# First full version of a pre-norm GNN layer in raw Bass: layernorm and node tables, sorted-edge check with fallback sort, one-hot expand and segment-sum loop, final projection

A Trainium2 kernel in raw Bass, reviewed for correctness before it was run.

## The reference

~~~python
import numpy as np
import jax
import jax.numpy as jnp
def _softmax(x, axis=-1):
    return jax.nn.softmax(x, axis=axis)
def _gelu(x):
    return jax.nn.gelu(x, approximate=True)
def _silu(x):
    return jax.nn.silu(x)
def _sigmoid(x):
    return jax.nn.sigmoid(x)
def _layernorm(x, axis=-1, eps=1e-05):
    m = jnp.mean(x, axis=axis, keepdims=True)
    v = jnp.var(x, axis=axis, keepdims=True)
    return (x - m) / jnp.sqrt(v + eps)
def _scatter_add(tgt, idx, src, axis=0):
    return tgt.at[idx].add(src)
def _segment_sum(src, seg, n):
    return jax.ops.segment_sum(src, seg, n)
kernel_name = 'mk_gnn_preln_d1_gnn_r8_8e445e'
def setup_inputs(seed: int=0):
    np.random.seed(seed)
    _w = jnp.asarray
    def _rec_inputs():
        import jax
        import jax.numpy as jnp
        _gk = jax.random.key(seed)
        x = -0.000202 + 1 * jax.random.normal(jax.random.fold_in(_gk, 1), (12500, 64), jnp.float32)
        src = jax.random.randint(jax.random.fold_in(_gk, 2), (400000,), 0, 12500, jnp.int32)
        dst = jnp.minimum((12500 * jax.random.uniform(jax.random.fold_in(_gk, 3), (400000,)) ** 2.0).astype(jnp.int32), 99999)
        _o = jnp.argsort(dst, stable=True)
        src = src[_o]
        dst = dst[_o]
        edge_weight1 = -0.000414295 + 0.999828 * jax.random.normal(jax.random.fold_in(_gk, 12), (400000, 1), jnp.float32)
        return (x, src, dst, edge_weight1)
    x, src, dst, edge_weight1 = _rec_inputs()
    def _L0_gnn_setup():
        import jax, jax.numpy as jnp
        import numpy as np
        N_NODES = 12500
        N_EDGES = 200000
        IN_FEATS = 64
        OUT_FEATS = 64
        EDGE_FEATS = 1
        key = jax.random.key(seed)
        ks = jax.random.split(key, 6)
        h = jax.random.normal(ks[0], (N_NODES, IN_FEATS), dtype=jnp.float32)
        e = jax.random.normal(ks[1], (N_EDGES, EDGE_FEATS), dtype=jnp.float32)
        src = jax.random.randint(ks[2], (N_EDGES,), 0, N_NODES, dtype=jnp.int32)
        dst = jax.random.randint(ks[3], (N_EDGES,), 0, N_NODES, dtype=jnp.int32)
        cat_dim = 2 * IN_FEATS + EDGE_FEATS
        W1 = jax.random.normal(ks[4], (cat_dim, OUT_FEATS), dtype=jnp.float32) / np.sqrt(cat_dim)
        b1 = jnp.zeros((OUT_FEATS,), dtype=jnp.float32)
        W2 = jax.random.normal(ks[5], (OUT_FEATS, OUT_FEATS), dtype=jnp.float32) / np.sqrt(OUT_FEATS)
        b2 = jnp.zeros((OUT_FEATS,), dtype=jnp.float32)
        return {'h': h, 'e': e, 'src': src, 'dst': dst, 'W1': W1, 'b1': b1, 'W2': W2, 'b2': b2}
    _L0_gnn_all = _L0_gnn_setup()
    _L0_gnn_in = {k: v for k, v in _L0_gnn_all.items() if k in ('W1', 'b1', 'W2', 'b2')}
    del _L0_gnn_all
    return {'x': x, 'src': src, 'dst': dst, 'edge_weight1': edge_weight1, 'L0_gnn_W1': _L0_gnn_in['W1'], 'L0_gnn_b1': _L0_gnn_in['b1'], 'L0_gnn_W2': _L0_gnn_in['W2'], 'L0_gnn_b2': _L0_gnn_in['b2']}
def reference(x, src, dst, edge_weight1, L0_gnn_W1, L0_gnn_b1, L0_gnn_W2, L0_gnn_b2):
    import jax
    import jax.numpy as jnp
    def _L0_gnn_ref(h, e, src, dst, W1, b1, W2, b2):
        import jax, jax.numpy as jnp
        import numpy as np
        N_NODES = 12500
        N_EDGES = 200000
        IN_FEATS = 64
        OUT_FEATS = 64
        EDGE_FEATS = 1
        x = jnp.concatenate([h[src], h[dst], e], axis=1)
        m = jax.nn.relu(x @ W1 + b1) @ W2 + b2
        h_new = jax.ops.segment_sum(m, dst, num_segments=h.shape[0])
        return h_new
    h = jnp.maximum(_layernorm(x, axis=-1), 0.0)
    x = x + _L0_gnn_ref(h, edge_weight1, src, dst, L0_gnn_W1, L0_gnn_b1, L0_gnn_W2, L0_gnn_b2)
    return x
_drawn_inputs = setup_inputs
def setup_inputs(seed=0):
    import zlib
    import numpy as np
    out = dict(_drawn_inputs(seed))
    spreads = {'L0_gnn_b1': (0.0, 0.1), 'L0_gnn_b2': (0.0, 0.1)}
    factors = {'edge_weight1': 4.986}
    for name, (base, spread) in spreads.items():
        noise = np.random.default_rng([zlib.crc32(name.encode()), seed]).standard_normal(out[name].shape)
        drawn = base * np.exp(spread * noise) if base else spread * noise
        out[name] = jnp.asarray(drawn.astype(out[name].dtype))
    for name, factor in factors.items():
        out[name] = (out[name] * factor).astype(out[name].dtype)
    return out
~~~

## The kernel

A first version; none has passed the check yet.

The kernel splits the first edge layer into a per-node table for the source, gathered by indirect DMA, and a per-node table for the destination, expanded by one-hot matmuls over 128-node windows. Edges sorted by destination go through in tiles of 128. Each tile visits the window of its first edge, and 97 extra visits cover the tiles that cross a window boundary. Values that pass through bf16 matmuls are split into three bf16 parts to keep fp32 accuracy, and a column of ones counts degrees for the second bias. A device-side check selects a counting sort only when the destinations are not sorted.

~~~python
import concourse.bass as bass
from concourse import mybir
from contextlib import ExitStack
def preln_gnn_layer(nc, x, src_cols, dst_cols, edge_cols, dst_flat, w1, b1, w2, b2, consts, out,
                    NODES, EDGES):
    fp32, bf16, i32 = mybir.dt.float32, mybir.dt.bfloat16, mybir.dt.int32
    ALU, ACT, AX = mybir.AluOpType, mybir.ActivationFunctionType, mybir.AxisListType
    ds = bass.ds
    P = 128
    F = 64
    TILES = EDGES // P
    WINDOWS = -(-NODES // P)
    TAIL = NODES - (WINDOWS - 1) * P
    EXTRA = WINDOWS - 1
    VISITS = TILES + EXTRA
    G = 6
    SLOTS = 3
    BATCHES = VISITS // G
    TURNS = BATCHES // SLOTS
    assert TILES * P == EDGES and BATCHES * G == VISITS and TURNS * SLOTS == BATCHES
    COLS = VISITS + G
    GROUP = 8
    GROUPS = -(-WINDOWS // GROUP)
    EPS = 1e-5
    FAR = float(1 << 20)
    CHECK_P = 125
    CHECK_N = EDGES // CHECK_P
    assert CHECK_P * CHECK_N == EDGES and WINDOWS % 2 == 0
    SORT_SLOTS = 5
    SORT_TURNS = TILES // SORT_SLOTS
    assert SORT_SLOTS * SORT_TURNS == TILES
    def group_windows(g):
        return min(GROUP, WINDOWS - g * GROUP)
    a_table = nc.dram_tensor("a_table", (WINDOWS * P, F), fp32).ap()
    sorted_src = nc.dram_tensor("sorted_src", (EDGES, 1), i32).ap()
    sorted_dst = nc.dram_tensor("sorted_dst", (EDGES, 1), i32).ap()
    sorted_edge = nc.dram_tensor("sorted_edge", (EDGES, 1), fp32).ap()
    a_rows = a_table.rearrange("(w p) f -> p w f", p=P)
    with ExitStack() as ctx:
        def sb(name, shape, dt):
            return ctx.enter_context(nc.sbuf_tensor(name, shape, dt))
        def pb(name, shape, dt):
            return ctx.enter_context(nc.psum_tensor(name, shape, dt))
        def sem(name):
            return ctx.enter_context(nc.semaphore(name))
        cst = sb("cst", [P, 3 * P + 1], fp32)
        ident = cst[:, 0:P]
        iota = cst[:, P:2 * P]
        before = cst[:, 2 * P:3 * P]
        next_first = cst[:, 3 * P:3 * P + 1]
        ones = sb("ones", [P, P], fp32)
        ident_bf = sb("ident_bf", [P, P], bf16)
        eps_col = sb("eps_col", [P, 1], fp32)
        w1a = sb("w1a", [P, P], fp32)
        w1b = sb("w1b", [P, P], fp32)
        w2d = sb("w2d", [P, P], fp32)
        we_rows = sb("we_rows", [P, F], fp32)
        b1_rows = sb("b1_rows", [P, F], fp32)
        b2_rows = sb("b2_rows", [P, F], fp32)
        x_sb = sb("x_sb", [P, WINDOWS, F], fp32)
        src_sb = sb("src_sb", [P, COLS], i32)
        dst_sb = sb("dst_sb", [P, COLS], i32)
        edge_sb = sb("edge_sb", [P, COLS], fp32)
        base_sb = sb("base_sb", [P, COLS], i32)
        rel_sb = sb("rel_sb", [P, COLS], fp32)
        win_row = sb("win_row", [1, G + COLS], i32)
        acc = sb("acc", [P, WINDOWS, F + 1], fp32)
        b_table = sb("b_table", [P, WINDOWS, 3, F], bf16)
        stat = sb("stat", [P, 5, WINDOWS], fp32)
        viol = sb("viol", [P, 1], fp32)
        flag = sb("flag", [1, 1], i32)
        counts = sb("counts", [P, 1], fp32)
        diag = sb("diag", [P, EXTRA], fp32)
        extra_tile = sb("extra_tile", [1, EXTRA], i32)
        extra_base = sb("extra_base", [P, EXTRA], fp32)
        idx = sb("idx", [P, SLOTS, G], i32)
        a_edge = sb("a_edge", [P, SLOTS, G, F], fp32)
        loop_buf = sb("loop_buf", [P, 3, SLOTS * G * F], fp32)
        ew, pre, rest = (loop_buf[:, n, :].rearrange("p (s g f) -> p s g f", s=SLOTS, g=G) for n in range(3))
        a_stage = a_edge[:, :, :, :].rearrange("p s g f -> p (s g f)")[:, 0:2 * GROUP * F].rearrange("p (s n) -> p s n", s=2)
        square = loop_buf[:, 0, 0:2 * GROUP * F].rearrange("p (s n) -> p s n", s=2)
        b_rest = loop_buf[:, 1:3, :].rearrange("p a n -> p (a n)")[:, 0:3 * GROUP * F].rearrange("p (s n) -> p s n", s=3)
        onehot = sb("onehot", [P, SLOTS, G, P], bf16)
        onehot_t = sb("onehot_t", [P, SLOTS, G, P], bf16)
        r_hi = sb("r_hi", [P, SLOTS, G, F + 1], bf16)
        r_mid = sb("r_mid", [P, SLOTS, G, F], bf16)
        r_lo = sb("r_lo", [P, SLOTS, G, F], bf16)
        check_a = acc[:, :, :].rearrange("p w f -> p (w f)")[0:CHECK_P, 0:CHECK_N + 1].bitcast(i32)
        check_b = b_table[:, :, :, :].rearrange("p w s f -> p (w s f)").bitcast(fp32)[0:CHECK_P, 0:CHECK_N]
        h_t = x_sb[:, :, :].rearrange("p w f -> p (w f)").rearrange("p (k n) -> p k n", n=P)
        sums = b_table[:, :, :, :].rearrange("p w s f -> p (w s f)").bitcast(fp32)[:, 0:WINDOWS * F]
        less = b_table[:, :, :, :].rearrange("p w s f -> p (w s f)").bitcast(fp32)
        bank = [pb(f"bank{i}", [P, 512], fp32) for i in range(7)]
        bank_t = [bank[s][:, 0:G * P // 2].bitcast(bf16).rearrange("p (g n) -> p g n", g=G) for s in range(3)]
        bank_b = [bank[3 + s][:, 0:G * F].rearrange("p (g f) -> p g f", g=G) for s in range(3)]
        bank_seg = bank[6][:, 0:G * (F + 1)].rearrange("p (g f) -> p g f", g=G)
        s_cst = sem("s_cst")
        s_setup = sem("s_setup")
        s_x = [sem(f"s_x{i}") for i in range(2)]
        s_x_again = sem("s_x_again")
        s_flat = sem("s_flat")
        s_src = sem("s_src")
        s_dst = sem("s_dst")
        s_edge = sem("s_edge")
        s_base = sem("s_base")
        s_viol = sem("s_viol")
        s_violsum = sem("s_violsum")
        s_flag = sem("s_flag")
        s_ln = sem("s_ln")
        s_sq = sem("s_sq")
        s_std = sem("s_std")
        s_h = sem("s_h")
        s_ht_ps = sem("s_ht_ps")
        s_ht = sem("s_ht")
        s_a_ps = sem("s_a_ps")
        s_a_sb = sem("s_a_sb")
        s_a_out = [sem(f"s_a_out{i}") for i in range(2)]
        s_b_ps = sem("s_b_ps")
        s_bfull = sem("s_bfull")
        s_bhi = sem("s_bhi")
        s_brest = sem("s_brest")
        s_bmid = sem("s_bmid")
        s_blo = sem("s_blo")
        s_prep = sem("s_prep")
        s_count = sem("s_count")
        s_count_ps = sem("s_count_ps")
        s_extra = sem("s_extra")
        s_tables = sem("s_tables")
        s_extra_cols = [sem(f"s_extra_cols{i}") for i in range(3)]
        s_idx = [sem(f"s_idx{i}") for i in range(SLOTS)]
        s_gather = [sem(f"s_gather{i}") for i in range(SLOTS)]
        s_oh = sem("s_oh")
        s_t = sem("s_t")
        s_oht = sem("s_oht")
        s_bx = sem("s_bx")
        s_ew = sem("s_ew")
        s_u = sem("s_u")
        s_pre = sem("s_pre")
        s_hi = sem("s_hi")
        s_rest = sem("s_rest")
        s_mid = sem("s_mid")
        s_lo = sem("s_lo")
        s_seg = sem("s_seg")
        s_acc = sem("s_acc")
        s_sums = sem("s_sums")
        s_ft_ps = sem("s_ft_ps")
        s_ft = sem("s_ft")
        s_f_ps = sem("s_f_ps")
        s_fin = sem("s_fin")
        s_fx = sem("s_fx")
        s_out = sem("s_out")
        q_less = sem("q_less")
        q_off_ps = sem("q_off_ps")
        q_off = sem("q_off")
        q_oh = sem("q_oh")
        q_rank = sem("q_rank")
        q_pos = sem("q_pos")
        q_vec = sem("q_vec")
        q_cols = sem("q_cols")
        q_out = [sem(f"q_out{i}") for i in range(SORT_SLOTS)]
        q_in = sem("q_in")
        q_win = sem("q_win")
        s_off = square[:, 0, 0:WINDOWS]
        s_hot = square[:, 0, P:P + WINDOWS]
        s_place = square[:, 0, 2 * P:2 * P + WINDOWS]
        s_pick = square[:, 0, 3 * P:3 * P + WINDOWS]
        s_winf = square[:, 1, 0:1]
        s_posf = square[:, 1, 1:2]
        s_posi = square[:, 1, 2:4].bitcast(i32)
        s_posm = square[:, 1, 4:6].bitcast(i32)
        s_posx = square[:, 1, 8:8 + SORT_SLOTS].bitcast(i32)
        s_col_src = square[:, 1, 16:16 + SORT_SLOTS].bitcast(i32)
        s_col_dst = square[:, 1, 24:24 + SORT_SLOTS].bitcast(i32)
        s_col_edge = square[:, 1, 32:32 + SORT_SLOTS]
        def pool_sort(pool):
            placed = pool.alloc_register("placed")
            pool.reg_mov(placed, 1)
            with pool.Fori(0, SORT_TURNS) as turn:
                for slot in range(SORT_SLOTS):
                    pool.wait_ge(q_cols, placed)
                    pool.reg_alu(placed, placed, 1, ALU.add)
                    where = s_posx[:, slot:slot + 1]
                    for table, col in ((sorted_src, s_col_src), (sorted_dst, s_col_dst), (sorted_edge, s_col_edge)):
                        pool.indirect_dma_start(table, bass.IndirectOffsetOnAxis(where, 0), col[:, slot:slot + 1], None).then_inc(q_out[slot], 16)
            for slot in range(SORT_SLOTS):
                pool.wait_ge(q_out[slot], 16 * 3 * SORT_TURNS)
            cols = "(p t) o -> p (t o)"
            pool.dma_start(base_sb[:, 0:TILES], sorted_dst.rearrange(cols, p=P)[0:1, :].to_broadcast([P, TILES])).then_inc(q_in, 16)
            pool.dma_start(dst_sb[:, 0:TILES], sorted_dst.rearrange(cols, p=P)).then_inc(q_in, 16)
            pool.dma_start(src_sb[:, 0:TILES], sorted_src.rearrange(cols, p=P)).then_inc(q_in, 16)
            pool.dma_start(edge_sb[:, 0:TILES], sorted_edge.rearrange(cols, p=P)).then_inc(q_in, 16)
        def vector_sort(dve):
            nc.vector.memset(s_place, 0.0).then_inc(q_less, 1)
            dve.wait_ge(q_less, 1)
            with dve.Fori(1, WINDOWS) as w:
                dve.wait_ge(q_less, w * 2 - 1)
                nc.vector.tensor_scalar(s_winf, iota[:, ds(w, 1)], float(P), None, ALU.mult).then_inc(q_less, 1)
                dve.wait_ge(q_less, w * 2)
                nc.vector.tensor_scalar(less[:, 0:TILES], dst_sb[:, 0:TILES], s_winf, 0.0, ALU.is_lt, ALU.add,
                                        accum_out=s_place[:, ds(w, 1)]).then_inc(q_less, 1)
            dve.wait_ge(q_off_ps, 1)
            nc.vector.tensor_copy(s_off, bank[5][:, 0:WINDOWS]).then_inc(q_vec, 1)
            dve.wait_ge(q_vec, 1)
            nc.vector.tensor_scalar(less[:, 0:TILES].bitcast(i32), dst_sb[:, 0:TILES], 7, None, ALU.arith_shift_right).then_inc(q_vec, 1)
            STEPS = 7
            def place_turn(turn, first):
                for slot in range(SORT_SLOTS):
                    tile = turn * SORT_SLOTS + slot
                    done = tile * STEPS + 2
                    dve.wait_ge(q_vec, done)
                    nc.vector.tensor_copy(s_winf, less[:, ds(tile, 1)].bitcast(i32)).then_inc(q_vec, 1)
                    dve.wait_ge(q_vec, done + 1)
                    nc.vector.tensor_scalar(s_hot, iota[:, 0:WINDOWS], s_winf, None, ALU.is_equal).then_inc(q_oh, 1)
                    dve.wait_ge(q_rank, tile + 1)
                    nc.vector.tensor_tensor(s_pick, s_off, bank[5][:, 0:WINDOWS], ALU.add).then_inc(q_vec, 1)
                    dve.wait_ge(q_vec, done + 2)
                    nc.vector.tensor_tensor(s_pick, s_pick, s_hot, ALU.mult).then_inc(q_vec, 1)
                    nc.vector.tensor_tensor(s_off, s_off, bank[5][:, P:P + WINDOWS], ALU.add)
                    dve.wait_ge(q_vec, done + 3)
                    nc.vector.tensor_reduce(s_posf, s_pick, AX.X, ALU.add).then_inc(q_vec, 1)
                    dve.wait_ge(q_vec, done + 4)
                    nc.vector.tensor_copy(s_posi[:, 0:1], s_posf).then_inc(q_vec, 1)
                    dve.wait_ge(q_vec, done + 5)
                    nc.vector.tensor_scalar(s_posi[:, 1:2], s_posi[:, 0:1], 7, None, ALU.arith_shift_right)
                    nc.vector.tensor_scalar(s_posm[:, 0:1], s_posi[:, 0:1], P - 1, None, ALU.bitwise_and).then_inc(q_vec, 1)
                    dve.wait_ge(q_vec, done + 6)
                    if not first:
                        dve.wait_ge(q_out[slot], turn * (16 * 3))
                    nc.vector.scalar_tensor_tensor(s_posx[:, slot:slot + 1], s_posm[:, 0:1], float(TILES), s_posi[:, 1:2], ALU.mult, ALU.add).then_inc(q_vec, 1)
                    nc.vector.tensor_copy(s_col_src[:, slot:slot + 1], src_sb[:, ds(tile, 1)])
                    nc.vector.tensor_copy(s_col_dst[:, slot:slot + 1], dst_sb[:, ds(tile, 1)])
                    dve.wait_ge(q_vec, done + 7)
                    nc.vector.tensor_copy(s_col_edge[:, slot:slot + 1], edge_sb[:, ds(tile, 1)]).then_inc(q_cols, 1)
            place_turn(0, True)
            with dve.Fori(1, SORT_TURNS) as turn:
                place_turn(turn, False)
            dve.wait_ge(q_in, 16 * 4)
        def tensor_sort(pe):
            pe.wait_ge(q_less, 2 * WINDOWS - 1)
            nc.tensor.matmul(bank[5][:, 0:WINDOWS], ones[:, :], s_place, start=True, stop=True).then_inc(q_off_ps, 1)
            pe.wait_ge(q_vec, 1)
            with pe.Fori(0, TILES) as tile:
                pe.wait_ge(q_oh, tile + 1)
                nc.tensor.matmul(bank[5][:, 0:WINDOWS], before, s_hot, start=True, stop=True)
                nc.tensor.matmul(bank[5][:, P:P + WINDOWS], ones[:, :], s_hot, start=True, stop=True).then_inc(q_rank, 1)
        def a_table_done(eng):
            for i in range(2):
                eng.wait_ge(s_a_out[i], 16 * len(range(i, GROUPS, 2)))
        block = ctx.enter_context(nc.Block())
        @block.sync
        def _(sp):
            sp.dma_start(cst[:, :], consts).then_inc(s_cst, 16)
            full = x[0:(WINDOWS - 1) * P, :].rearrange("(w p) f -> p w f", p=P)
            for g in range(GROUPS):
                n = group_windows(g)
                if g >= 2:
                    sp.wait_ge(s_x[g % 2], 16 * (g // 2))
                if g == GROUPS - 1:
                    sp.wait_ge(s_setup, 1)
                    if n > 1:
                        sp.dma_start(x_sb[:, g * GROUP:WINDOWS - 1, :], full[:, g * GROUP:WINDOWS - 1, :]).then_inc(s_x[g % 2], 16)
                    sp.dma_start(x_sb[0:TAIL, WINDOWS - 1, :], x[(WINDOWS - 1) * P:NODES, :]).then_inc(s_x[g % 2], 16)
                else:
                    sp.dma_start(x_sb[:, g * GROUP:g * GROUP + n, :], full[:, g * GROUP:g * GROUP + n, :]).then_inc(s_x[g % 2], 16)
            for g in range(GROUPS):
                n = group_windows(g)
                sp.wait_ge(s_a_sb, g + 1)
                sp.dma_start(a_rows[:, g * GROUP:g * GROUP + n, :],
                             a_stage[:, g % 2, 0:n * F].rearrange("p (w f) -> p w f", f=F)).then_inc(s_a_out[g % 2], 16)
            sp.wait_ge(s_extra, 1)
            sp.wait_ge(s_src, 16)
            sp.wait_ge(s_dst, 16)
            sp.wait_ge(s_edge, 16)
            with nc.allow_non_contiguous_dma("one column of four-byte values"):
                with sp.Fori(0, EXTRA) as v:
                    tile = sp.value_load(extra_tile[0:1, ds(v, 1)], min_val=0, max_val=TILES - 1)
                    for n, cols in enumerate((src_sb, dst_sb, edge_sb)):
                        sp.dma_start(cols[:, ds(v + TILES, 1)], cols[:, ds(tile, 1)]).then_inc(s_extra_cols[n], 16)
            for n in range(3):
                sp.wait_ge(s_extra_cols[n], 16 * EXTRA)
            sp.wait_ge(s_b_ps, GROUPS)
            sp.dma_start(x_sb[:, 0:WINDOWS - 1, :], full).then_inc(s_x_again, 16)
            sp.dma_start(x_sb[0:TAIL, WINDOWS - 1, :], x[(WINDOWS - 1) * P:NODES, :]).then_inc(s_x_again, 16)
            def load_indices(turn, slot):
                sp.dma_start(idx[:, slot, :], src_sb[:, ds((turn * SLOTS + slot) * G, G)]).then_inc(s_idx[slot], 16)
            for slot in range(SLOTS):
                load_indices(0, slot)
            with sp.Fori(1, TURNS) as turn:
                for slot in range(SLOTS):
                    sp.wait_ge(s_gather[slot], turn * (16 * G))
                    load_indices(turn, slot)
            for g in range(GROUPS):
                n = group_windows(g)
                sp.wait_ge(s_fin, g + 1)
                last = g == GROUPS - 1
                m = n - 1 if last else n
                if m:
                    sp.dma_start(out[g * GROUP * P:(g * GROUP + m) * P, :].rearrange("(w p) f -> p w f", p=P),
                                 x_sb[:, g * GROUP:g * GROUP + m, :]).then_inc(s_out, 16)
                if last:
                    sp.dma_start(out[(WINDOWS - 1) * P:NODES, :], x_sb[0:TAIL, WINDOWS - 1, :]).then_inc(s_out, 16)
            sp.wait_ge(s_out, 16 * (GROUPS + 1))
        @block.scalar
        def _(act):
            act.wait_ge(s_setup, 1)
            for k in range(2):
                act.dma_start(w1a[k * F:(k + 1) * F, k * F:(k + 1) * F], w1[0:F, :]).then_inc(s_cst, 16)
                act.dma_start(w1b[k * F:(k + 1) * F, k * F:(k + 1) * F], w1[F:2 * F, :]).then_inc(s_cst, 16)
                act.dma_start(w2d[k * F:(k + 1) * F, k * F:(k + 1) * F], w2).then_inc(s_cst, 16)
            act.dma_start(we_rows[:, :], w1[2 * F:2 * F + 1, :].partition_broadcast(P) if False else w1[2 * F:2 * F + 1, :].to_broadcast([P, F])).then_inc(s_cst, 16)
            act.dma_start(b1_rows[:, :], b1.unsqueeze(0).to_broadcast([P, F])).then_inc(s_cst, 16)
            act.dma_start(b2_rows[:, :], b2.unsqueeze(0).to_broadcast([P, F])).then_inc(s_cst, 16)
            rows = dst_flat.rearrange("(p n) -> p n", p=CHECK_P)
            act.dma_start(check_a[:, 0:CHECK_N], rows).then_inc(s_flat, 16)
            with nc.allow_non_contiguous_dma("one value a row"):
                act.dma_start(check_a[0:CHECK_P - 1, CHECK_N:CHECK_N + 1], rows[1:CHECK_P, 0:1]).then_inc(s_flat, 16)
            act.dma_start(base_sb[:, 0:TILES], dst_cols[0:1, :].to_broadcast([P, TILES])).then_inc(s_base, 16)
            act.dma_start(dst_sb[:, 0:TILES], dst_cols).then_inc(s_dst, 16)
            act.dma_start(src_sb[:, 0:TILES], src_cols).then_inc(s_src, 16)
            act.dma_start(edge_sb[:, 0:TILES], edge_cols).then_inc(s_edge, 16)
            for g in range(GROUPS):
                n = group_windows(g)
                w = slice(g * GROUP, g * GROUP + n)
                act.wait_ge(s_ln, 3 * g + 2 if False else 5 * g + 3)
                if g >= 2:
                    act.wait_ge(s_ln, 5 * (g - 2) + 4)
                nc.scalar.activation(square[:, g % 2, 0:n * F], x_sb[:, w, :].rearrange("p w f -> p (w f)"), ACT.Square).then_inc(s_sq, 1)
                act.wait_ge(s_ln, 5 * g + 4)
                nc.scalar.activation(stat[:, 3, w], stat[:, 2, w], ACT.Sqrt, bias=eps_col[:, :], scale=1.0 / F).then_inc(s_std, 1)
            for g in range(GROUPS):
                n = group_windows(g)
                act.wait_ge(s_ht_ps, g + 1)
                nc.scalar.copy(h_t[:, g * 4:g * 4 + n // 2, :].rearrange("p k n -> p (k n)"), bank[g % 2][:, 0:n * F]).then_inc(s_ht, 1)
                act.wait_ge(s_a_ps, g + 1)
                if g >= 2:
                    act.wait_ge(s_a_out[g % 2], 16 * (g // 2))
                nc.scalar.copy(a_stage[:, g % 2, 0:n * F], bank[2 + g % 2][:, 0:n * F]).then_inc(s_a_sb, 1)
            for g in range(GROUPS):
                n = group_windows(g)
                w = slice(g * GROUP, g * GROUP + n)
                act.wait_ge(s_bfull, g + 1)
                nc.scalar.copy(b_table[:, w, 0, :], b_rest[:, 0, 0:n * F].rearrange("p (w f) -> p w f", f=F)).then_inc(s_bhi, 1)
                act.wait_ge(s_brest, g + 1)
                nc.scalar.copy(b_table[:, w, 1, :], b_rest[:, 1, 0:n * F].rearrange("p (w f) -> p w f", f=F)).then_inc(s_bmid, 1)
            def one_hot_out(batch, slot):
                act.wait_ge(s_t, batch + 1)
                nc.scalar.copy(onehot_t[:, slot, :, :], bank_t[slot]).then_inc(s_oht, 1)
            act.wait_ge(s_tables, 1)
            one_hot_out(0, 0)
            with act.Fori(0, TURNS) as turn:
                for slot in range(SLOTS):
                    batch = turn * SLOTS + slot
                    act.wait_ge(s_pre, batch + 1)
                    nc.scalar.activation(r_hi[:, slot, :, 0:F], pre[:, slot, :, :], ACT.Relu).then_inc(s_hi, 1)
                    act.wait_ge(s_rest, batch + 1)
                    nc.scalar.copy(r_mid[:, slot, :, :], rest[:, slot, :, :]).then_inc(s_mid, 1)
                    one_hot_out(batch + 1, (slot + 1) % SLOTS)
            for g in range(GROUPS):
                n = group_windows(g)
                act.wait_ge(s_ft_ps, g + 1)
                nc.scalar.copy(sums[:, g * GROUP * F:(g * GROUP + n) * F], bank[g % 2][:, 0:n * F]).then_inc(s_ft, 1)
        @block.gpsimd
        def _(pool):
            pool.wait_ge(s_flag, 1)
            unsorted = pool.value_load(flag[0:1, 0:1], min_val=0, max_val=1)
            with pool.If(unsorted):
                pool_sort(pool)
            a_table_done(pool)
            used = pool.alloc_register("used")
            pool.reg_mov(used, 1)
            def gather(turn, slot, first):
                pool.wait_ge(s_idx[slot], (turn + 1) * 16)
                if not first:
                    pool.wait_ge(s_u, used)
                    pool.reg_alu(used, used, 1, ALU.add)
                for v in range(G):
                    pool.indirect_dma_start(a_edge[:, slot, v, :], None, a_table,
                                            bass.IndirectOffsetOnAxis(idx[:, slot, v:v + 1], 0)).then_inc(s_gather[slot], 16)
            for slot in range(SLOTS):
                gather(0, slot, True)
            with pool.Fori(1, TURNS) as turn:
                for slot in range(SLOTS):
                    gather(turn, slot, False)
            pool.wait_ge(s_acc, G * (BATCHES + 1))
            for g in range(GROUPS):
                n = group_windows(g)
                w = slice(g * GROUP, g * GROUP + n)
                nc.gpsimd.tensor_copy(sums[:, g * GROUP * F:(g * GROUP + n) * F].rearrange("p (w f) -> p w f", f=F), acc[:, w, 0:F]).then_inc(s_sums, 1)
        @block.vector
        def _(dve):
            nc.vector.memset(w1a[:, :], 0.0)
            nc.vector.memset(w1b[:, :], 0.0)
            nc.vector.memset(w2d[:, :], 0.0)
            nc.vector.memset(x_sb[F:P, WINDOWS - 1, :], 0.0)
            nc.vector.memset(check_a[96:CHECK_P, CHECK_N:CHECK_N + 1], NODES)
            nc.vector.memset(eps_col[:, :], EPS)
            nc.vector.memset(ones[:, :], 1.0).then_inc(s_setup, 1)
            dve.wait_ge(s_cst, 16 * 10)
            nc.vector.tensor_copy(ident_bf[:, :], ident).then_inc(s_setup, 1)
            for g in range(GROUPS):
                n = group_windows(g)
                w = slice(g * GROUP, g * GROUP + n)
                many = [P, n, F]
                dve.wait_ge(s_x[g % 2], 16 * (g // 2 + 1) if g < GROUPS - 1 else 16 * (g // 2 + 1 + (n > 1)))
                nc.vector.tensor_reduce(stat[:, 0, w], x_sb[:, w, :], AX.X, ALU.add).then_inc(s_ln, 1)
                dve.wait_ge(s_ln, 5 * g + 1)
                nc.vector.tensor_scalar(stat[:, 1, w], stat[:, 0, w], 1.0 / F, None, ALU.mult).then_inc(s_ln, 1)
                dve.wait_ge(s_ln, 5 * g + 2)
                nc.vector.tensor_tensor(x_sb[:, w, :], x_sb[:, w, :], stat[:, 1, w].unsqueeze(2).to_broadcast(many), ALU.subtract).then_inc(s_ln, 1)
                dve.wait_ge(s_sq, g + 1)
                nc.vector.tensor_reduce(stat[:, 2, w], square[:, g % 2, 0:n * F].rearrange("p (w f) -> p w f", f=F), AX.X, ALU.add).then_inc(s_ln, 1)
                dve.wait_ge(s_std, g + 1)
                nc.vector.reciprocal(stat[:, 4, w], stat[:, 3, w]).then_inc(s_ln, 1)
                dve.wait_ge(s_ln, 5 * g + 5)
                nc.vector.scalar_tensor_tensor(x_sb[:, w, :], x_sb[:, w, :], 0.0, stat[:, 4, w].unsqueeze(2).to_broadcast(many),
                                               ALU.max, ALU.mult).then_inc(s_h, 1)
            dve.wait_ge(s_flat, 32)
            nc.vector.tensor_tensor(check_b, check_a[:, 0:CHECK_N], check_a[:, 1:CHECK_N + 1], ALU.is_gt).then_inc(s_viol, 1)
            nc.vector.memset(viol[:, :], 0.0).then_inc(s_viol, 1)
            dve.wait_ge(s_viol, 2)
            nc.vector.tensor_reduce(viol[0:CHECK_P, :], check_b, AX.X, ALU.max).then_inc(s_viol, 1)
            dve.wait_ge(s_violsum, 1)
            nc.vector.tensor_scalar(flag[0:1, 0:1], bank[4][0:1, 0:1], 1.0, None, ALU.min).then_inc(s_flag, 1)
            dve.wait_ge(s_base, 16)
            dve.wait_ge(s_dst, 16)
            dve.wait_ge(s_src, 16)
            dve.wait_ge(s_edge, 16)
            dve.wait_ge(s_flag, 1)
            unsorted = dve.value_load(flag[0:1, 0:1], min_val=0, max_val=1)
            with dve.If(unsorted):
                vector_sort(dve)
            nc.vector.memset(win_row[:, :], 0).then_inc(s_prep, 1)
            dve.wait_ge(s_prep, 1)
            nc.vector.tensor_scalar(win_row[0:1, G:G + TILES], base_sb[0:1, 0:TILES], 7, None, ALU.arith_shift_right).then_inc(s_prep, 1)
            nc.vector.tensor_copy(win_row[0:1, G + TILES:G + VISITS], iota[0:1, 1:WINDOWS]).then_inc(s_prep, 1)
            nc.vector.tensor_scalar(check_b[0:EXTRA, 0:TILES], base_sb[0:EXTRA, 0:TILES], next_first[0:EXTRA, :], 0.0,
                                    ALU.is_lt, ALU.add, accum_out=counts[0:EXTRA, :]).then_inc(s_prep, 1)
            dve.wait_ge(s_prep, 4)
            nc.vector.tensor_scalar(diag[0:EXTRA, :], ident[0:EXTRA, 0:EXTRA], counts[0:EXTRA, :], None, ALU.mult).then_inc(s_count, 1)
            nc.vector.tensor_scalar(base_sb[:, 0:TILES], base_sb[:, 0:TILES], -P, None, ALU.bitwise_and).then_inc(s_prep, 1)
            dve.wait_ge(s_prep, 5)
            nc.vector.tensor_tensor(rel_sb[:, 0:TILES], dst_sb[:, 0:TILES], base_sb[:, 0:TILES], ALU.subtract).then_inc(s_prep, 1)
            nc.vector.memset(rel_sb[:, VISITS:COLS], -1.0)
            nc.vector.memset(edge_sb[:, VISITS:COLS], 0.0)
            dve.wait_ge(s_count_ps, 1)
            tiles_before = bank[5][:, 0:EXTRA]
            nc.vector.tensor_scalar(extra_tile[0:1, :], bank[5][0:1, 0:EXTRA], -1.0, 0.0, ALU.add, ALU.max).then_inc(s_extra, 1)
            nc.vector.tensor_scalar(extra_base[:, :], tiles_before, 0.0, FAR, ALU.is_equal, ALU.mult).then_inc(s_prep, 1)
            dve.wait_ge(s_prep, 7)
            nc.vector.scalar_tensor_tensor(extra_base[:, :], iota[:, 1:WINDOWS], float(P), extra_base[:, :], ALU.mult, ALU.add).then_inc(s_prep, 1)
            for g in range(GROUPS):
                n = group_windows(g)
                w = slice(g * GROUP, g * GROUP + n)
                c = slice(0, n * F)
                dve.wait_ge(s_b_ps, g + 1)
                if g >= 1:
                    dve.wait_ge(s_bmid, g)
                nc.vector.tensor_tensor(b_rest[:, 0, c].rearrange("p (w f) -> p w f", f=F),
                                        bank[g % 2][:, c].rearrange("p (w f) -> p w f", f=F),
                                        b1_rows[:, :].unsqueeze(1).to_broadcast([P, n, F]), ALU.add).then_inc(s_bfull, 1)
                dve.wait_ge(s_bhi, g + 1)
                nc.vector.tensor_tensor(b_rest[:, 1, c].rearrange("p (w f) -> p w f", f=F),
                                        b_rest[:, 0, c].rearrange("p (w f) -> p w f", f=F), b_table[:, w, 0, :], ALU.subtract).then_inc(s_brest, 1)
                dve.wait_ge(s_bmid, g + 1)
                nc.vector.tensor_tensor(b_table[:, w, 2, :], b_rest[:, 1, c].rearrange("p (w f) -> p w f", f=F),
                                        b_table[:, w, 1, :], ALU.subtract).then_inc(s_blo, 1)
            nc.vector.memset(acc[:, :, :], 0.0).then_inc(s_prep, 1)
            nc.vector.memset(r_hi[:, :, :, F:F + 1], 1.0)
            nc.vector.memset(bank_seg, 0.0).then_inc(s_seg, 1)
            for n in range(3):
                dve.wait_ge(s_extra_cols[n], 16 * EXTRA)
            nc.vector.tensor_tensor(rel_sb[:, TILES:VISITS], dst_sb[:, TILES:VISITS], extra_base[:, :], ALU.subtract).then_inc(s_tables, 1)
            dve.wait_ge(s_tables, 1)
            dve.wait_ge(s_prep, 9)
            def one_hots(batch, slot):
                nc.vector.tensor_tensor(onehot[:, slot, :, :], rel_sb[:, ds(batch * G, G)].unsqueeze(2).to_broadcast([P, G, P]),
                                        iota.unsqueeze(1).to_broadcast([P, G, P]), ALU.is_equal).then_inc(s_oh, 1)
            def edge_terms(batch, slot):
                nc.vector.tensor_tensor(ew[:, slot, :, :], edge_sb[:, ds(batch * G, G)].unsqueeze(2).to_broadcast([P, G, F]),
                                        we_rows[:, :].unsqueeze(1).to_broadcast([P, G, F]), ALU.mult).then_inc(s_ew, 1)
            def accumulate(batch):
                windows = [dve.value_load(win_row[0:1, ds(batch * G + v, 1)], min_val=0, max_val=WINDOWS - 1) for v in range(G)]
                for v in range(G):
                    if v == 0:
                        dve.wait_ge(s_seg, batch + 1)
                    else:
                        dve.wait_ge(s_acc, batch * G + v)
                    here = acc[:, ds(windows[v], 1), :].rearrange("p w f -> p (w f)")
                    nc.vector.tensor_tensor(here, here, bank_seg[:, v, :], ALU.add).then_inc(s_acc, 1)
            one_hots(0, 0)
            edge_terms(0, 0)
            with dve.Fori(0, TURNS) as turn:
                for slot in range(SLOTS):
                    batch = turn * SLOTS + slot
                    after = (slot + 1) % SLOTS
                    dve.wait_ge(s_ew, batch + 1)
                    dve.wait_ge(s_gather[slot], (turn + 1) * (16 * G))
                    nc.vector.tensor_tensor(pre[:, slot, :, :], ew[:, slot, :, :], a_edge[:, slot, :, :], ALU.add).then_inc(s_u, 1)
                    dve.wait_ge(s_u, batch + 1)
                    dve.wait_ge(s_bx, batch + 1)
                    nc.vector.tensor_tensor(pre[:, slot, :, :], pre[:, slot, :, :], bank_b[slot], ALU.add).then_inc(s_pre, 1)
                    one_hots(batch + 1, after)
                    dve.wait_ge(s_hi, batch + 1)
                    nc.vector.scalar_tensor_tensor(rest[:, slot, :, :], pre[:, slot, :, :], 0.0, r_hi[:, slot, :, 0:F],
                                                   ALU.max, ALU.subtract).then_inc(s_rest, 1)
                    edge_terms(batch + 1, after)
                    dve.wait_ge(s_mid, batch + 1)
                    nc.vector.tensor_tensor(r_lo[:, slot, :, :], rest[:, slot, :, :], r_mid[:, slot, :, :], ALU.subtract).then_inc(s_lo, 1)
                    accumulate(batch)
            accumulate(BATCHES)
            for g in range(GROUPS):
                n = group_windows(g)
                w = slice(g * GROUP, g * GROUP + n)
                many = [P, n, F]
                edge_bias = b_rest[:, g % 2, 0:n * F].rearrange("p (w f) -> p w f", f=F)
                dve.wait_ge(s_acc, G * (BATCHES + 1))
                dve.wait_ge(s_x_again, 32)
                nc.vector.tensor_tensor(edge_bias, acc[:, w, F:F + 1].to_broadcast(many), b2_rows[:, :].unsqueeze(1).to_broadcast(many), ALU.mult).then_inc(s_fx, 1)
                dve.wait_ge(s_fx, 2 * g + 1)
                nc.vector.tensor_tensor(x_sb[:, w, :], x_sb[:, w, :], edge_bias, ALU.add).then_inc(s_fx, 1)
                dve.wait_ge(s_fx, 2 * g + 2)
                dve.wait_ge(s_f_ps, g + 1)
                nc.vector.tensor_tensor(x_sb[:, w, :], x_sb[:, w, :], bank[2 + g % 2][:, 0:n * F].rearrange("p (w f) -> p w f", f=F), ALU.add).then_inc(s_fin, 1)
        @block.tensor
        def _(pe):
            pe.wait_ge(s_setup, 2)
            for g in range(GROUPS):
                n = group_windows(g)
                pe.wait_ge(s_h, g + 1)
                if g >= 2:
                    pe.wait_ge(s_ht, g - 1)
                for k in range(n // 2):
                    w = g * GROUP + 2 * k
                    last = nc.tensor.transpose(bank[g % 2][:, k * P:(k + 1) * P], x_sb[:, w:w + 2, :].rearrange("p w f -> p (w f)"), ident)
                last.then_inc(s_ht_ps, 1)
                pe.wait_ge(s_ht, g + 1)
                if g >= 2:
                    pe.wait_ge(s_a_sb, g - 1)
                for k in range(n // 2):
                    last = nc.tensor.matmul(bank[2 + g % 2][:, k * P:(k + 1) * P], h_t[:, g * 4 + k, :], w1a[:, :], start=True, stop=True)
                last.then_inc(s_a_ps, 1)
            pe.wait_ge(s_viol, 3)
            nc.tensor.matmul(bank[4][:, 0:1], ones[:, :], viol[:, :], start=True, stop=True).then_inc(s_violsum, 1)
            pe.wait_ge(s_flag, 1)
            unsorted = pe.value_load(flag[0:1, 0:1], min_val=0, max_val=1)
            with pe.If(unsorted):
                tensor_sort(pe)
            pe.wait_ge(s_count, 1)
            nc.tensor.matmul(bank[5][:, 0:EXTRA], ones[0:EXTRA, :], diag[0:EXTRA, :], start=True, stop=True).then_inc(s_count_ps, 1)
            for g in range(GROUPS):
                n = group_windows(g)
                if g >= 2:
                    pe.wait_ge(s_bfull, g - 1)
                for k in range(n // 2):
                    last = nc.tensor.matmul(bank[g % 2][:, k * P:(k + 1) * P], h_t[:, g * 4 + k, :], w1b[:, :], start=True, stop=True)
                last.then_inc(s_b_ps, 1)
            pe.wait_ge(s_blo, GROUPS)
            def transposes(batch, slot):
                pe.wait_ge(s_oh, batch + 1)
                for v in range(G):
                    last = nc.tensor.transpose(bank_t[slot][:, v, :], onehot[:, slot, v, :], ident_bf[:, :])
                last.then_inc(s_t, 1)
            def expand(batch, slot, windows):
                pe.wait_ge(s_oht, batch + 1)
                for v in range(G):
                    for part in range(3):
                        last = nc.tensor.matmul(bank_b[slot][:, v, :], onehot_t[:, slot, v, :],
                                                b_table[:, ds(windows[v], 1), part, :].rearrange("p w f -> p (w f)"),
                                                start=part == 0, stop=part == 2)
                last.then_inc(s_bx, 1)
            def load_windows(batch):
                return [pe.value_load(win_row[0:1, ds(batch * G + (G + v), 1)], min_val=0, max_val=WINDOWS - 1) for v in range(G)]
            pe.wait_ge(s_tables, 1)
            transposes(0, 0)
            expand(0, 0, load_windows(0))
            with pe.Fori(0, TURNS) as turn:
                for slot in range(SLOTS):
                    batch = turn * SLOTS + slot
                    after = (slot + 1) % SLOTS
                    windows = load_windows(batch + 1)
                    transposes(batch + 1, after)
                    expand(batch + 1, after, windows)
                    pe.wait_ge(s_lo, batch + 1)
                    pe.wait_ge(s_acc, batch * G + G)
                    for v in range(G):
                        nc.tensor.matmul(bank_seg[:, v, :], onehot[:, slot, v, :], r_hi[:, slot, v, :], start=True, stop=False)
                        nc.tensor.matmul(bank_seg[:, v, 0:F], onehot[:, slot, v, :], r_mid[:, slot, v, :], start=False, stop=False)
                        last = nc.tensor.matmul(bank_seg[:, v, 0:F], onehot[:, slot, v, :], r_lo[:, slot, v, :], start=False, stop=True)
                    last.then_inc(s_seg, 1)
            for g in range(GROUPS):
                n = group_windows(g)
                pe.wait_ge(s_sums, g + 1)
                if g >= 2:
                    pe.wait_ge(s_ft, g - 1)
                for k in range(n // 2):
                    w = g * GROUP + 2 * k
                    last = nc.tensor.transpose(bank[g % 2][:, k * P:(k + 1) * P], sums[:, w * F:(w + 2) * F], ident)
                last.then_inc(s_ft_ps, 1)
                pe.wait_ge(s_ft, g + 1)
                if g >= 2:
                    pe.wait_ge(s_fin, g - 1)
                for k in range(n // 2):
                    last = nc.tensor.matmul(bank[2 + g % 2][:, k * P:(k + 1) * P], sums[:, g * GROUP * F + k * P:g * GROUP * F + (k + 1) * P], w2d[:, :], start=True, stop=True)
                last.then_inc(s_f_ps, 1)
def kernel(x, src, dst, edge_weight1, L0_gnn_W1, L0_gnn_b1, L0_gnn_W2, L0_gnn_b2):
    import numpy as np
    import concourse.bacc as bacc
    from concourse import mybir as mb
    from concourse.bass_utils import run_bass_kernel_spmd
    P = 128
    nodes, feats = x.shape
    edges = src.shape[0]
    cols = lambda a: np.ascontiguousarray(np.asarray(a).reshape(-1, P).T)
    consts = np.concatenate([
        np.eye(P, dtype=np.float32),
        np.tile(np.arange(P, dtype=np.float32), (P, 1)),
        np.triu(np.ones((P, P), np.float32), 1),
        (P * np.arange(1, P + 1, dtype=np.float32))[:, None],
    ], axis=1)
    arrays = {
        "x_in": np.ascontiguousarray(x), "src_cols": cols(src), "dst_cols": cols(dst),
        "edge_cols": cols(edge_weight1), "dst_flat": np.ascontiguousarray(dst),
        "w1": np.ascontiguousarray(L0_gnn_W1), "b1": np.ascontiguousarray(L0_gnn_b1),
        "w2": np.ascontiguousarray(L0_gnn_W2), "b2": np.ascontiguousarray(L0_gnn_b2), "consts": consts,
    }
    nc = bacc.Bacc("TRN2", target_bir_lowering=False, num_devices=1)
    args = [nc.dram_tensor(n, a.shape, mb.dt.from_np(a.dtype), kind="ExternalInput").ap() for n, a in arrays.items()]
    out = nc.dram_tensor("out", (nodes, feats), mb.dt.float32, kind="ExternalOutput").ap()
    preln_gnn_layer(nc, *args, out, nodes, edges)
    r = run_bass_kernel_spmd(nc, [arrays], core_ids=[0])
    return r.results[0]["out"]
~~~

## The check

The check is the build for the chip, then a run in the instruction-level simulator with its race detector on. The run must end, and the outputs must be finite and agree with the reference within bounds. The ways it can end:

A. it passes
B. a data race: two accesses to the same memory (SBUF, PSUM or DRAM) that nothing orders, a PSUM bank conflict among them
C. a semaphore race: a wait that different increments can meet, or an increment or clear that is not ordered with a wait and can change what the wait sees
D. deadlock or hang: instructions wait on each other for ever, whether the build finds the cycle, the simulator stops, or the run times out
E. NaN or inf turns up in an output or on the way
F. wrong values: finite, but they differ from the reference by more than the check allows
G. a read of memory that was never written or still holds another tile's data, or an access out of bounds
H. the build refuses the kernel: no space, an operand or instruction that the hardware rules do not allow, or a check of the builder such as low-precision accumulation
I. the chip stops the program with an error

## The review, before the run

**Sizes.** TILES=3125, WINDOWS=98, TAIL=84, EXTRA=97, VISITS=3222, BATCHES=537, TURNS=179, GROUPS=13 with a last group of two windows. Every assert holds. SBUF adds up to about 208,100 bytes per partition. The Trainium skill's SBUF page leaves about 208 KiB (212,992 bytes), so it fits with little to spare. PSUM uses seven of eight banks. The reference sorts `dst`, so `flag` is 0 and the sort branches are built but not run.

**Segment bank (bank 6).** DVE's memset makes `s_seg` 1, and PE batch b makes it b+2. `accumulate(b)` waits for b+1, so it consumes batch b-1. The `G` leading zeros in `win_row` give that same shift. PE waits `s_acc >= batch*G + G` before overwriting the bank. That wait also orders the first add of a batch behind the last add of the previous one. The final `accumulate(BATCHES)` needs 538, and 1+537 arrive.

**Loop progress.** PE's look-ahead needs `s_oh` b+2, which DVE gives before it waits `s_hi`. It also needs `s_oht` b+2, which ACT gives after `s_mid`. PE then needs `s_lo` b+1 and `accumulate(b)`, which depends only on segment b-1. There is no cycle. The look-ahead batch 537 reads `rel_sb` of -1, zero edges and zero windows. Its last `win_row` index is 3233 of 3234.

**Three-slot buffers.** `onehot`, `r_hi`, `r_mid` and `r_lo` are rewritten only after DVE has waited for segment b-2, while their old content is batch b-2 or b-3. `onehot_t` and `bank_b` are closed through `s_bx`, `s_pre` and `s_oht`. `bank_t` is closed because `expand` waits `s_oht`.

**Gather.** SP reloads `idx[slot]` after `s_gather[slot] >= turn*96`. Pool waits `s_idx` and then `s_u >= used`; turn 1, slot 0 waits for 1, which is batch 0. All six DMAs of a turn are awaited together, and the next six are issued only after that. The counter ends at 17,184.

**Aliases.**
- `h_t` over `x_sb`: ACT writes a group only after its transposes finish. The reload of `x` waits `s_b_ps` 13.
- `a_stage` over `a_edge`: `a_table_done` waits 112 and 96, the full counts.
- `check_a` over `acc`: the memset on partitions 96–124 precedes the DMA through `s_setup`. The last row keeps the sentinel 12500.
- `sums` over `b_table`: Pool waits `s_acc` 3228, which follows PE's last segment and so its last `expand`.
- `b_rest` over `pre` and `rest`: `s_hi` and `s_mid` have been waited.

**DVE read-after-write.** `s_prep` runs 1 to 9 and each dependent step waits for it. `extra_base` has no direct wait before `rel_sb[:, TILES:VISITS]`. The round trip `s_bfull` → ACT → `s_bhi` orders it.

**DMA counts.** `s_cst` gets 10 DMAs, `s_x[0]` ends at 128, each `s_extra_cols` at 1552 and `s_out` at 224. All match their waits.

**Uninitialised reads.** Tail rows 84–127 of window 97 are zeroed and later hold finite `h_t` data that is never stored. The degree column of `r_hi`, the spare columns and `win_row` are all set.

**Algorithm.** The extra visit for window w takes the last tile whose first `dst` is below 128w. With sorted edges it is the only such tile that can hold edges of w, so nothing is lost or counted twice. A count of zero adds FAR, so no row matches. Rows outside the window get finite messages that the zero one-hot removes.

**PSUM flags.** Groups in one bank run one after another. The PSUM page of the Trainium skill says a start clears bits and not data, so earlier slices survive. The least trusted place is the segment group: `r_hi` starts 65 columns with `stop=False`, and the closing `r_lo` covers only 64. No matmul with `stop=True` covers the degree column. The written-bit rules make its value right, but a stricter group check could object.

**Other doubts.** Three remain: `rearrange("p w f -> p (w f)")` on a size-one dynamic window of stride 192, register pressure in the unrolled loops, and the integer immediate `-P`. All three are build matters, and nothing in the code contradicts them.

Chances: A 0.64, B 0.07, C 0.03, D 0.05, E 0.01, F 0.05, G 0.04, H 0.10, I 0.01.

Forecast: A

## The result

The version passed the check.

## Why

The pass confirms that the path the test inputs take is built, ordered and accurate enough. No ablation or earlier try is shown, so the slips below come from reading the code and were not run.

**Segment bank.** One bank holds the sums of a batch, and `s_seg` and `s_acc` hand it back and forth. The memset gives `s_seg` 1 and PE's batch b gives b+2. `dve.wait_ge(s_seg, batch + 1)` in `accumulate(batch)` therefore reads batch b-1. PE's `pe.wait_ge(s_acc, batch * G + G)` holds its overwrite until those six adds are done. The DVE lookup uses `batch * G + v` and PE uses `batch * G + (G + v)`, so the G leading zeros of `win_row` absorb the same shift. Giving both lookups one offset would either add sums into the wrong windows or expand the wrong window's table. Dropping the `s_acc` wait would let PE write while DVE reads.

**Adds into one window.** Neighbouring visits often hit the same window, so each add reads what the last one wrote. Within a batch, `dve.wait_ge(s_acc, batch * G + v)` orders them. The first add relies on `s_seg`, which PE raises only after the previous batch's adds.

**Look-ahead.** PE expands batch b+1 before it waits for `s_lo` of batch b. What it needs is `s_oh` and `s_oht` at b+2. DVE issues `one_hots(batch + 1, after)` before `dve.wait_ge(s_hi, batch + 1)`, and ACT transfers the transpose after `s_mid`; neither waits on segment b. Had `accumulate` read the current batch at its place in the trip, it would need segment b while PE's wait as written needs `s_acc` from that same accumulate, which is a cycle.

**Boundary visits.** An extra visit for window w takes the last tile whose first destination is below 128w. In sorted order, a tile that starts below 128w and holds an edge of w must be that tile, because the next one starts at or above 128w. A count of zero would clamp to tile 0, and `FAR` keeps that tile from being counted twice.

**Shared memory.** `x_sb` serves as input, normalised rows, `h_t` and the reloaded input. `sp.wait_ge(s_b_ps, GROUPS)` keeps the reload behind the last reader of `h_t`. `sums` lies over `b_table`, and `pool.wait_ge(s_acc, G * (BATCHES + 1))` follows the last segment and so the last `expand`. A reload gated only on `s_a_sb` would not be ordered behind the second table's matmuls, which also read `h_t`.

**Gather counts.** Six DMAs share `s_gather[slot]`, and DVE waits for `(turn + 1) * (16 * G)`, the full total. Pool starts the next six only after `s_idx`, which SP raises after that same total. A wait for part of the sum could be met by another DMA's increments.

**Numbers.** Values that pass through the bf16 one-hot matmuls travel as three bf16 parts, and each later part is the fp32 remainder of the ones before, rounded to bf16. The column of ones in `r_hi` counts edges for `b2`. Its group opens with 65 columns and closes with 64, which the build and simulator accepted.

**Not settled.** The reference sorts `dst`, so `flag` is 0. The three sort bodies were built but not executed, and their semaphore arithmetic and bank 5 use are not run. The `FAR` case very likely never arose either, because the destinations crowd near zero. The margin under the error bound is not shown.

## On a chip

The sort branch was not executed by this check, and a chip run on these inputs would skip it too, since the code branches on `flag`. The segment groups rely on a start clearing written-bits but leaving earlier slices' data, which the Trainium skill's "PSUM — Partial Sum Buffer" reports as measured on trn2; this kernel's own run on a chip, its engine timing included, is not shown.

## The review in hindsight

The forecast was right. The deciding step was counting `s_seg` and `s_acc` across the one-batch lag, then following PE's look-ahead to show that neither `s_oht` nor `s_oh` depends on segment b. That ruled out two failures, a race on bank 6 and a cycle among the engines.

The separate check of `extra_base` was also worth making: the `s_prep` wait for 9 comes after the read, so what orders it is the round trips through ACT in between, such as `s_bfull` to `s_bhi`. The SBUF total of about 208,100 bytes holds when the tensors are added up.

The place it trusted least, the 65-column start closed by a 64-column stop, did no harm. The other build doubts, the size-one dynamic rearrange, register pressure and the `-P` immediate, were accepted as well. They were left open rather than closed by a line, which the review said.

One limit is stated only in passing: the sort branches "are built but not run". The forecast of a pass covers the sorted path alone.

## What to carry to other kernels

When a consumer lags its producer by a batch, write out the semaphore values for the first, second and last trip, and check that every index lookup uses the same shift as the waits. For each buffer that aliases another, find the last reader of the old content and the wait that puts the new writer behind it. When several DMAs are in flight together on one semaphore, wait for their full total. A pass shows no more of a branch that the inputs do not take than that it builds, so name such branches as not run.
